# An LSTM layer followed by a convolution and state-space scan layer

A Trainium2 kernel in Tile, and a series of changes to it. Each change is traced through the code, then its result is given.

The kernel loads the LSTM weights into `wraw`, splits each of eight chunks into scaled F16 high and low parts, and keeps TensorE busy meanwhile with `warm` matmuls into `fps[1]`. The loop over `t` then runs one LSTM step per trip, with `h_mm`, `bias_mm` and `x_mm` on TensorE and two `Chain` halves whose operations are issued by `ORDER` on VectorE and ScalarE. Each half passes from `Z` and `zp` through `gate`, `u`, `G1` and `tc` to the F16 state in `stat`, which is the stationary operand of the next step's `h_mm`. `Filler` fits the second layer's work (convolution, projections, softplus, scan, output) into gaps and lends out the two `fps` banks. Tile tracks every read and write of a tile and places the semaphores between engines.

## The inputs

The reference program's inputs, by name, type and shape:

~~~text
x: float32 [8, 512, 512]
cond_1024: float32 [8, 512]
L0_cond_Wx: float32 [512, 2048]
L0_cond_Wh: float32 [512, 2048]
L0_cond_b: float32 [2048]
L1_cond_conv_b: float32 [512]
L1_cond_Wp: float32 [512, 128]
L1_cond_bp: float32 [128]
L1_cond_Ws: float32 [512, 64]
L1_cond_bs: float32 [64]
L1_cond_A_log: float32 [64]
L1_cond_dt_log: float32 [64]
L1_cond_Wo: float32 [64, 512]
L1_cond_bo: float32 [512]
~~~

## The kernel

This version passes the check below.

~~~python
from contextlib import ExitStack
import concourse.bass as bass
import concourse.tile as tile
from concourse import mybir
from concourse.masks import make_identity
from concourse._compat import with_exitstack
F16 = mybir.dt.float16
F32 = mybir.dt.float32
I32 = mybir.dt.int32
AF = mybir.ActivationFunctionType
ALU = mybir.AluOpType
AX = mybir.AxisListType
PSUM = bass.MemoryType.PSUM
NB = 8
BLK = 32
NT = BLK * NB
EXP1 = float(1 << 23)
FMAX = 65504.0
ORDER = "TA tA aA gA bA TB vA oA aB gB cA jA tB kA bB oB vB pA mA iA jB cB lA kB pB iB mB lB f f q E"
PE_ORDER = ((0, 0), (0, 1), (1, 0), (0, 2), (0, 3), (1, 1), (1, 2), (1, 3))
DUMMY = 4
TAILD = 14
LN2 = 0.6931471805599453
SC4 = (0.50000000196943715, 0.16666578983769903, 0.10006213430882915, 0.06990354708447671, 0.07043664317052891)
class Filler:
    def __init__(self, banks):
        self.q = {q: [] for q in ("po", "xa", "xd", "pl2", "d2", "al2", "pl", "dve", "al", "sp")}
        self.done = {}
        self.n = 0
        self.banks = banks
        self.free = {i: -10 for i in range(len(banks))}
    def add(self, eng, fn, deps=(), after=-1, gap=1, take=None, give=None, cost=1):
        k = self.n
        self.n += 1
        self.q[eng].append((k, fn, tuple(d for d in deps if d is not None), after, gap, take, give, cost))
        return k
    def _try(self, eng, step):
        q = self.q[eng]
        if not q:
            return 0
        k, fn, deps, after, gap, take, give, cost = q[0]
        if step is not None and step <= after:
            return 0
        for d in deps:
            if d not in self.done or (step is not None and self.done[d] + gap > step):
                return 0
        if take is not None:
            ok = [i for i, f in self.free.items() if step is None or f < step]
            if not ok:
                return 0
            i = min(ok, key=lambda i: self.free[i])
            take["i"], take["b"] = i, self.banks[i]
            del self.free[i]
        q.pop(0)
        fn()
        self.done[k] = -10 if step is None else step
        if give is not None:
            self.free[give["i"]] = self.done[k]
        return cost
    def pop(self, eng, step):
        return self._try(eng, step)
    def drain(self, engs=("po", "xa", "xd", "al2", "d2", "d2", "d2", "pl2", "pl2", "pl", "pl", "dve", "al", "sp"),
              upto=None):
        def more(e):
            return self.q[e] and (upto is None or self.q[e][0][0] <= upto)
        while any([more(e) and self._try(e, None) for e in engs]):
            pass
@with_exitstack
def lstm_conv_ssm_kernel(ctx: ExitStack, tc: tile.TileContext, xT, condT, wx, wh, brow, cbp, wpp, bpp,
                         wsp, bsp, alogp, dtlogp, wop, bop, outT):
    nc = tc.nc
    T = xT.shape[2]
    NBLK = T // BLK
    l1blocks = [(i * BLK, BLK, 0) for i in range(NBLK - 1)] + [(T - 32, 16, 4), (T - 16, 8, 4), (T - 8, 8, 2)]
    v, s, pe, sp = nc.vector, nc.scalar, nc.tensor, nc.sync
    cp = ctx.enter_context(tc.tile_pool(name="cp", bufs=1))
    st = ctx.enter_context(tc.tile_pool(name="st", bufs=2))
    pp = ctx.enter_context(tc.tile_pool(name="pp", bufs=1, space=PSUM))
    xbuf = [cp.tile([128, 4, NT], F32, name=f"x{i}") for i in range(4)]
    wb = [[cp.tile([128, 4, 4, 512], F16, name=f"w{m}{p}") for p in "hl"] for m in "hx"]
    wraw = cp.tile([128, 8, 2048], F32, name="wraw")
    def carve(slot, off, shape, parts=128):
        n = 1
        for d in shape:
            n *= d
        a = wraw[0:parts, slot, off:off + n]
        if len(shape) == 2:
            a = a.rearrange("p (a b) -> p a b", a=shape[0])
        elif len(shape) == 3:
            a = a.rearrange("p (a b c) -> p a b c", a=shape[0], b=shape[1])
        return a
    ms = tc.manual_schedule()
    ms.__enter__()
    def const(src, name, q=sp):
        t = cp.tile(list(src.shape), F32, name=name)
        q.dma_start(t, src)
        return t
    def load_x(n, t0=0, t1=BLK):
        if n < NBLK:
            sp.dma_start(xbuf[n % 4][:, :, t0 * NB:t1 * NB],
                         xT[:, :, n * BLK + t0:n * BLK + t1, :].rearrange("p k t b -> p k (t b)"))
    seq = [(m, k) for k in range(4) for m in range(2)]
    for c, (m, k) in enumerate(seq):
        for q in range(2):
            sp.dma_start(wraw[:, c, 1024 * q:1024 * q + 1024],
                         (wh, wx)[m][:, k, 2 * q:2 * q + 2].rearrange("p q c -> p (q c)"))
        if c == 0:
            cond = const(condT, "cond", s)
            braw = cp.tile([64, 512], F32, name="braw")
            nc.gpsimd.memset(braw, 0.0)
            s.dma_start(braw[0:4], brow)
            s.dma_start(braw[32:36], brow)
            al2 = cp.tile([64, 2], F32, name="al2")
            s.dma_start(al2[:, 0:1], alogp)
            s.dma_start(al2[:, 1:2], dtlogp)
        if c == 1:
            load_x(0, 0, 16)
    load_x(0, 16, BLK)
    load_x(1)
    cb, wp, bp = const(cbp, "cb"), const(wpp, "wp"), const(bpp, "bp")
    ws, bs, wo, bo = const(wsp, "ws"), const(bsp, "bs"), const(wop, "wo"), const(bop, "bo")
    hb = [cp.tile([128, 4, BLK, NB], F32, name=f"hb{i}") for i in range(2)]
    stat = [cp.tile([128, 4, 32], F16, name=f"stat{i}") for i in range(2)]
    xs = [cp.tile([128, 4, BLK // 2, 32], F16, name=f"xs{i}") for i in range(2)]
    xc = cp.tile([128, 4, NT], F32, name="xc")
    gate = [[cp.tile([128, 128], F32, name=f"gate{h}{i}") for i in range(4)] for h in range(2)]
    seen = cp.tile([128, 1], F32, name="seen")
    x2b = [cp.tile([128, 4, 7 * NB + NT], F32, name=f"x2b{i}") for i in range(3)]
    hpb = [[pp.tile([128, 512], F32, name=f"hp{h}{i}") for i in range(2)] for h in range(2)]
    hp = [[t[:, 0:256] for t in r] for r in hpb]
    zp = [pp.tile([128, 64], F32, name=f"zp{i}") for i in range(2)]
    fps = [pp.tile([128, 2 * NT], F32, name=f"fps{i}") for i in range(2)]
    ident = cp.tile([128, 128], F32, name="ident")
    make_identity(nc, ident)
    bmov = cp.tile([128, 512], F16, name="bmov")
    nc.gpsimd.memset(bmov, 0.0)
    bst = cp.tile([128, 4, 32], F16, name="bst")
    v.memset(bst, 0.0)
    for j in range(2):
        v.scalar_tensor_tensor(bst[:, :, 16 * j:16 * j + 8], ident[:, 0:4].unsqueeze(2).to_broadcast([128, 4, 8]), 2048.0,
                               ident[:, 32:36].unsqueeze(2).to_broadcast([128, 4, 8]), op0=ALU.mult, op1=ALU.add)
    for t in x2b:
        nc.gpsimd.memset(t, 0.0)
    for i in range(2):
        v.memset(stat[i], 0.0)
    for h in range(2):
        for i in range(4):
            v.memset(gate[h][i], 0.0)
    hln2 = cp.tile([128, 1], F32, name="hln2")
    v.memset(hln2, LN2 / 2)
    half = cp.tile([128, 1], F32, name="half")
    v.memset(half, 0.5)
    def softplus_act(a, e, x):
        s.activation(e, a, AF.Exp, scale=-1.0)
        s.activation(a, a, AF.Tanh, scale=0.5, bias=hln2[0:64])
        s.activation(x, a, AF.Square, scale=-0.5, bias=half[0:64])
    def softplus_dve(a, e, x, r, p):
        return [lambda: v.tensor_scalar(p, x, SC4[4], SC4[3], op0=ALU.mult, op1=ALU.add),
                lambda: v.scalar_tensor_tensor(e, a, 1.0, e, op0=ALU.add, op1=ALU.mult),
                lambda: v.tensor_tensor(p, p, x, op=ALU.mult),
                lambda: v.scalar_tensor_tensor(p, p, SC4[2], x, op0=ALU.add, op1=ALU.mult),
                lambda: v.scalar_tensor_tensor(p, p, SC4[1], x, op0=ALU.add, op1=ALU.mult),
                lambda: v.scalar_tensor_tensor(p, p, SC4[0], e, op0=ALU.add, op1=ALU.mult),
                lambda: v.tensor_tensor(r, r, p, op=ALU.add)]
    dect = {}
    for L in sorted(set(L for _, L, _ in l1blocks)):
        dect[L] = cp.tile([64, NB, L], F32, name=f"dect{L}")
        v.memset(dect[L], 0.0)
    carry = cp.tile([64, NB], F32, name="carry")
    v.memset(carry, 0.0)
    sp2 = [cp.tile([64, 2], F32, name=f"sp2{i}") for i in range(5)]
    s.activation(sp2[0], al2, AF.Abs)
    softplus_act(*sp2[0:3])
    dt = sp2[3][:, 1:2]
    dec = cp.tile([64, 1], F32, name="dec")
    decay = [lambda: v.tensor_scalar(sp2[3], al2, 0.0, None, op0=ALU.max), *softplus_dve(*sp2),
             lambda: v.tensor_tensor(dec, sp2[3][:, 0:1], dt, op=ALU.mult),
             lambda: v.tensor_scalar(dec, dec, -1.0, 1.0, op0=ALU.mult, op1=ALU.add)]
    for d in dect.values():
        decay.append(lambda d=d: v.tensor_scalar(d[:, :, 1:], d[:, :, 1:], dec, None, op0=ALU.add))
    s2 = cp.tile([128, 8, 2], F32, name="s2")
    sq = cp.tile([128, 8], F32, name="sq")
    SW = cp.tile([128, 8, 2], F32, name="sw")
    SX = cp.tile([128, 8], F32, name="sx")
    RH = cp.tile([128, 4], F32, name="rh")
    shm = cp.tile([128, 4, 8], F32, name="shm")
    junk = cp.tile([128, 1024], F16, name="junk")
    wpart = lambda w, g: w.rearrange("p (q h c) -> p q h c", h=2, c=256)[:, :, :, 64 * (g == 0):64 + 192 * (g == 0)]
    CLS = (0, 1)
    def norm(c):
        for q in range(2):
            s.activation(junk, wraw[:, c, 1024 * q:1024 * q + 1024], AF.Square, accum_out=s2[:, c, q:q + 1])
    def scales(c):
        m, k = seq[c]
        i = slice(c, c + 1)
        v.tensor_tensor(sq[:, i], s2[:, c, 0:1], s2[:, c, 1:2], op=ALU.add)
        v.tensor_single_scalar(sq.bitcast(I32)[:, i], sq.bitcast(I32)[:, i], 0x7F000000, op=ALU.bitwise_and)
        for j in range(2):
            v.tensor_scalar(SW.bitcast(I32)[:, c, j:j + 1], sq.bitcast(I32)[:, i], -0.5, (196 - j) * EXP1,
                            op0=ALU.mult, op1=ALU.add)
        v.tensor_scalar(SX.bitcast(I32)[:, i], SW.bitcast(I32)[:, c, 0:1], -1.0, 254 * EXP1, op0=ALU.mult, op1=ALU.add)
        if m == 0:
            v.tensor_scalar(SX[:, i], SX[:, i], 32768.0, None, op0=ALU.min)
            v.tensor_scalar(shm[:, k], SX[:, i].to_broadcast([128, 8]), 0.5, None, op0=ALU.mult)
            v.tensor_scalar(RH.bitcast(I32)[:, k:k + 1], SX.bitcast(I32)[:, i], -1.0, 254 * EXP1,
                            op0=ALU.mult, op1=ALU.add)
    def hi(eng, c, g, q=slice(0, 4)):
        m, k = seq[c]
        dst = wpart(wb[m][0][:, k].rearrange("p q c -> p (q c)"), g)[:, q]
        src = wpart(wraw[:, c], g)[:, q]
        sc = SW[:, c, 1 - g:2 - g]
        if eng is s:
            s.activation(dst, src, AF.Copy, scale=sc)
        else:
            eng.tensor_scalar(dst, src, sc, None, op0=ALU.mult)
    def lo(c, g):
        m, k = seq[c]
        for h in range(2):
            w = [wpart(wb[m][p][:, k].rearrange("p q c -> p (q c)"), g)[:, :, h] for p in range(2)]
            v.scalar_tensor_tensor(w[1], wpart(wraw[:, c], g)[:, :, h], SW[:, c, 1 - g:2 - g], w[0],
                                   op0=ALU.mult, op1=ALU.subtract)
    def split(eng, c, src, dst, tmp):
        eng.tensor_scalar(tmp, src, SX[:, c:c + 1], None, op0=ALU.mult)
        eng.tensor_scalar(tmp, tmp, FMAX, -FMAX, op0=ALU.min, op1=ALU.max)
        eng.tensor_copy(dst[0], tmp)
        eng.tensor_tensor(dst[1], tmp, dst[0], op=ALU.subtract)
    def x_parts(n, k, t0=0, t1=BLK):
        pr = lambda a: a[:, k, t0 * NB:t1 * NB].rearrange("p (m j b) -> p m j b", j=2, b=NB)
        st_ = xs[n % 2][:, k, t0 // 2:t1 // 2].rearrange("p m (j r) -> p m j r", j=2)
        return pr(xbuf[n % 4]), pr(xc), (st_[:, :, :, 0:8], st_[:, :, :, 8:16])
    def stationary(eng, c):
        m, k = seq[c]
        if m:
            src, tmp, dst = x_parts(0, k, 0, 12)
        else:
            src, tmp, dst = cond[:, k], xc[:, k, 248:256], (stat[0][:, k, 0:8], stat[0][:, k, 8:16])
        split(eng, c, src, dst, tmp)
    def warm(n, w):
        for _ in range(n):
            pe.matmul(fps[1][:, 0:256], ident, w, start=True, stop=True)
    def bias_mm(P, h):
        for q in range(4):
            pe.matmul(hp[h][P % 2][32 * q:32 * q + 32, :], bst[:, q], bmov[:, 256 * h:256 * h + 256],
                      start=True, stop=False, tile_position=(0, 32 * q), skip_group_check=True)
    def x_mm(P, h, ks):
        S = xs[P // (BLK // 2) % 2]
        for k in ks:
            for W in wb[1]:
                for q in range(4):
                    pe.matmul(hp[h][P % 2][32 * q:32 * q + 32, :], S[:, k, P % (BLK // 2)],
                              W[:, k, q, 256 * h:256 * h + 256],
                              start=False, stop=False, tile_position=(0, 32 * q), skip_group_check=True)
    def h_mm(t, h, ks):
        S = stat[t % 2]
        o = 16 * (t % 2)
        for k in ks:
            for wi, W in enumerate(wb[0]):
                for q in range(4):
                    pe.matmul(hp[h][(t // 2) % 2][32 * q:32 * q + o + 16, :], S[:, k, 0:o + 16],
                              W[:, k, q, 256 * h:256 * h + 256],
                              start=False, stop=(k == 3 and wi == 1),
                              tile_position=(0, 32 * q), skip_group_check=True)
    b2 = cp.tile([64, 512], F32, name="b2")
    for g, f in ((0, 0.5), (1, 1.0)):
        w = [a.rearrange("p (h c) -> p h c", c=256)[:, :, 64 * (g == 0):64 + 192 * (g == 0)] for a in (b2, braw)]
        nc.gpsimd.tensor_scalar(w[0], w[1], f, None, op0=ALU.mult)
    nc.gpsimd.tensor_scalar(bmov[0:64], b2, 1.0 / 2048, None, op0=ALU.mult)
    v.scalar_tensor_tensor(bmov[32:64], bmov[32:64], -2048.0, b2[32:64], op0=ALU.mult, op1=ALU.add)
    for h in range(2):
        bias_mm(0, h)
    for c, (m, k) in enumerate(seq):
        norm(c)
        warm(DUMMY, wraw[:, c, 1024:1280])
        scales(c)
        if c:
            for g in CLS:
                lo(c - 1, g)
        if c < 7:
            if m:
                hi(nc.gpsimd, c, 0)
                hi(nc.gpsimd, c, 1)
            else:
                hi(s, c, 0)
                hi(nc.gpsimd, c, 1)
            stationary(nc.gpsimd, c)
        else:
            hi(nc.gpsimd, c, 1)
            hi(s, c, 0, slice(0, 2))
            hi(v, c, 0, slice(2, 4))
            stationary(v, c)
            for g in CLS:
                lo(c, g)
    for k in range(4):
        for h in range(2):
            h_mm(0, h, (k,))
        for h in range(2):
            x_mm(0, h, (k,))
    cv = carve(0, 0, (4, NT))
    e, w, x = (carve(0, 1024 + 256 * i, (NT,), 64) for i in range(3))
    lt = [[carve(1, 1024 * i + 256 * j, (NT,), 64) for j in range(4)] + [carve(2, 1024 * i, (4, NT))] for i in range(2)]
    fl = Filler(fps)
    for f in decay:
        fl.add("dve", f)
    wpj = wraw[:, 3:5].rearrange("p s c -> p (s c)").rearrange("p (j k c) -> p j k c", j=8, k=4)
    bpc = cp.tile([128, 1], F32, name="bpc")
    bk0 = {}
    for k in range(4):
        last = fl.add("pl", lambda k=k: pe.matmul(bk0["b"][:, 0:1], wp[:, k], cb[:, k:k + 1], start=k == 0, stop=k == 3),
                      take=bk0 if k == 0 else None)
    fl.add("al", lambda: s.activation(bpc, bk0["b"][:, 0:1], AF.Identity, bias=bp), deps=(last,), gap=0, give=bk0)
    for k in range(4):
        for j in range(8):
            fl.add("al", lambda k=k, j=j: s.activation(wpj[:, j, k], wp[:, k], AF.Copy, scale=cond[:, k, j:j + 1]))
    xlast = {}
    def add_x(n, t0=0, after=-1):
        for k in range(4):
            src, tmp, dst = x_parts(n, k, t0)
            c = 2 * k + 1
            def f(src=src, tmp=tmp, c=c):
                nc.gpsimd.tensor_scalar(tmp, src, SX[:, c:c + 1], None, op0=ALU.mult)
                nc.gpsimd.tensor_scalar(tmp, tmp, FMAX, -FMAX, op0=ALU.min, op1=ALU.max)
            a = fl.add("po", f, deps=(xlast.get((n - 1, k)),), after=after)
            a = fl.add("xa", lambda tmp=tmp, dst=dst: s.activation(dst[0], tmp, AF.Copy), deps=(a,), after=after)
            xlast[n, k] = fl.add("xd", lambda tmp=tmp, dst=dst: v.tensor_tensor(dst[1], tmp, dst[0], op=ALU.subtract),
                                 deps=(a,), after=after)
    hist = []
    def add_l1(i, t0, L, pk):
        n, r0 = divmod(t0, BLK)
        N = L * NB
        A = t0 + L - 1
        X, Xp = x2b[i % 3], x2b[(i + 2) % 3]
        H0 = 7 * NB
        Lp = l1blocks[i - 1][1] if i else 0
        p1 = hist[-1] if i else {}
        p2 = hist[-2] if i > 1 else {}
        me = {}
        hist.append(me)
        u, ab, rl, C, o = lt[i % 2]
        unit, cost = max(N / 128, 1), N / 300 + 0.15
        kk = 1
        free = hist[-4].get("out") if i > 2 else None
        halo = None
        if i:
            halo = fl.add("al", lambda: s.activation(X[:, :, 0:H0], Xp[:, :, Lp * NB:Lp * NB + H0], AF.Copy),
                          deps=(p1["x2"], free), after=A)
        x2 = []
        for k in range(0, 4, kk):
            def f(k=k):
                v.scalar_tensor_tensor(X[:, k:k + kk, H0:H0 + N],
                                       hb[n % 2][:, k:k + kk, r0:r0 + L, :].rearrange("p k t b -> p k (t b)"), RH[:, k:k + 1],
                                       xbuf[n % 4][:, k:k + kk, r0 * NB:r0 * NB + N], op0=ALU.mult, op1=ALU.add)
            x2 += [fl.add("dve", f, deps=(free,), after=A, cost=kk * cost)] * kk
        me["x2"] = x2[-1]
        cvd = {}
        for j in range(8):
            for k in range(pk, 4):
                def f(k=k, j=j):
                    src = X[:, k, j * NB:j * NB + N]
                    if j:
                        v.scalar_tensor_tensor(cv[:, k, 0:N], src, cond[:, k, j:j + 1], cv[:, k, 0:N],
                                               op0=ALU.mult, op1=ALU.add)
                    elif pk:
                        s.activation(cv[:, k, 0:N], src, AF.Copy, scale=cond[:, k, 0:1])
                    else:
                        s.activation(cv[:, k, 0:N], src, AF.Identity, bias=cb[:, k:k + 1], scale=cond[:, k, 0:1])
                deps = (halo, x2[k], p1.get("proj")) if j == 0 else (cvd[k],) if j == 1 else ()
                cvd[k] = fl.add("dve" if j else "al", f, after=A, deps=deps, cost=cost)
        bk = {}
        for k in range(4):
            def f(k=k, bk=bk):
                pe.matmul(bk["b"][0:64, 0:N], ws[:, k], X[:, k, H0:H0 + N], start=k == 0, stop=k == 3)
            last = fl.add("pl", f, deps=(x2[k], p2.get("u")), after=A, take=bk if k == 0 else None, cost=unit)
        fl.add("al", lambda bk=bk: s.activation(u[:, 0:N], bk["b"][0:64, 0:N], AF.Identity, bias=bs),
               deps=(last,), gap=0, give=bk)
        bk = {}
        mms = [(wpj[:, j, k], X[:, k, j * NB:j * NB + N], (halo, x2[k])) for k in range(pk) for j in range(8)]
        mms += [(wp[:, k], cv[:, k, 0:N], (cvd[k],)) for k in range(pk, 4)]
        for m, (w_, r_, deps) in enumerate(mms):
            def f(m=m, w_=w_, r_=r_, bk=bk):
                pe.matmul(bk["b"][:, 0:N], w_, r_, start=m == 0, stop=m == len(mms) - 1)
            last = fl.add("pl", f, deps=deps, after=A, take=None if m else bk, cost=unit)
        me["proj"] = last
        b = bpc if pk else bp
        def act1(bk=bk):
            s.activation(ab[:, 0:N], bk["b"][0:64, 0:N], AF.Abs, bias=b[0:64])
            s.activation(rl[:, 0:N], bk["b"][0:64, 0:N], AF.Relu, bias=b[0:64])
        def act2(bk=bk):
            softplus_act(ab[:, 0:N], e[:, 0:N], x[:, 0:N])
            s.activation(C[:, 0:N], bk["b"][64:128, 0:N], AF.Tanh, bias=b[64:128])
        last = fl.add("al2", act1, deps=(last, p2.get("wo")), gap=0)
        last = fl.add("al2", act2, deps=(last, p1.get("y")), give=bk)
        for f in softplus_dve(ab[:, 0:N], e[:, 0:N], x[:, 0:N], rl[:, 0:N], w[:, 0:N]):
            fl.add("d2", f, deps=(last,), cost=cost)
        def tb(a):
            return a[:, 0:N].rearrange("p (t b) -> p t b", b=NB)
        def bt(a):
            return a[:, 0:N].rearrange("p (b t) -> p t b", b=NB)
        me["u"] = fl.add("d2", lambda: v.scalar_tensor_tensor(bt(e), tb(rl), dt, tb(u), op0=ALU.mult, op1=ALU.mult),
                         cost=cost)
        fl.add("d2", lambda: v.scalar_tensor_tensor(bt(e)[:, 0], carry, dec, bt(e)[:, 0],
                                                    op0=ALU.mult, op1=ALU.add), cost=0.3)
        fl.add("d2", lambda: v.tensor_tensor_scan(w[:, 0:N], dect[L].rearrange("p b t -> p (b t)"), e[:, 0:N], 0.0,
                                                  op0=ALU.mult, op1=ALU.add), cost=cost)
        fl.add("d2", lambda: v.tensor_copy(carry, bt(w)[:, L - 1]), cost=0.2)
        me["y"] = y = fl.add("d2", lambda: v.tensor_tensor(tb(C), tb(C), bt(w), op=ALU.mult), cost=cost)
        kb = min(2 * NT // N, 4)
        for k0 in range(0, 4, kb):
            bk = {}
            for k in range(k0, k0 + kb):
                def f(k=k, bk=bk):
                    pe.matmul(bk["b"][:, k % kb * N:k % kb * N + N], wo[:, k], C[:, 0:N], start=True, stop=True)
                me["wo"] = last = fl.add("pl2", f, deps=(y,), take=None if k % kb else bk, cost=unit)
            for k in range(k0, k0 + kb):
                def g(k=k, bk=bk):
                    v.scalar_tensor_tensor(o[:, k, 0:N], bk["b"][:, k % kb * N:k % kb * N + N], bo[:, k:k + 1],
                                           X[:, k, H0:H0 + N], op0=ALU.add, op1=ALU.add)
                me["out"] = fl.add("d2", g, deps=(last,), gap=0, give=bk if k == k0 + kb - 1 else None, cost=cost)
        fl.add("sp", lambda: sp.dma_start(outT[:, :, t0:t0 + L, :].rearrange("p k t b -> p k (t b)"), o[:, :, 0:N]),
               deps=(me["out"],))
    add_x(0, 12)
    class Chain:
        def __init__(self, t, half):
            h = half
            self.o = 16 * (t % 2)
            self.S = stat[(t + 1) % 2][:, 2 * h:2 * h + 2, 16 - self.o:32 - self.o]
            self.G, self.Gn = gate[h][t % 4], gate[h][(t + 1) % 4]
            self.P, self.zp = hp[h][(t // 2) % 2], zp[h]
            self.hf = hb[(t // BLK) % 2][:, 2 * h:2 * h + 2, t % BLK, :]
            self.shm = shm[:, 2 * h:2 * h + 2].rearrange("p k b -> p (k b)")
            self.Z = st.tile([128, 8, 32], F32, tag=f"Z{h}", name=f"Z{t}_{h}")
            self.zo = st.tile([128, 16], F32, tag=f"zo{h}", name=f"zo{t}_{h}")
            self.u = st.tile([128, 2, 16], F32, tag=f"u{h}", name=f"u{t}_{h}")
            self.G1 = st.tile([128, 16], F32, tag=f"G1{h}", name=f"G1{t}_{h}")
            self.tc = st.tile([128, 16], F32, tag=f"tc{h}", name=f"tc{t}_{h}", bufs=4)
        def T(self):
            v.transpose(self.Z[:, 0:6].rearrange("p g r -> p (g r)"), self.P[:, 0:192])
        def t(self):
            v.transpose(self.Z[:, 6:8].rearrange("p g r -> p (g r)"), self.P[:, 192:256])
        def a(self):
            o = self.o
            v.tensor_tensor(self.zp[:, 0:48].rearrange("p (g b) -> p g b", b=8),
                            self.Z[:, 0:6, o:o + 8], self.Z[:, 0:6, o + 8:o + 16], op=ALU.add)
        def b(self):
            o = self.o
            v.tensor_tensor(self.zo.rearrange("p (g b) -> p g b", b=8),
                            self.Z[:, 6:8, o:o + 8], self.Z[:, 6:8, o + 8:o + 16], op=ALU.add)
        def g(self):
            s.activation(self.G[:, 0:48], self.zp[:, 0:48], AF.Tanh)
        def o_(self):
            s.activation(self.G[:, 48:64], self.zo, AF.Tanh)
        def v(self):
            v.scalar_tensor_tensor(self.u, self.G[:, 16:48].rearrange("p (a s) -> p a s", a=2), 1.0,
                                   self.G.rearrange("p (a s) -> p a s", a=2)[:, :, 0:16], op0=ALU.add, op1=ALU.mult)
        def c(self):
            v.scalar_tensor_tensor(self.zp[:, 48:64], self.u[:, 1], 0.5, self.u[:, 0], op0=ALU.mult, op1=ALU.add)
        def k(self):
            s.activation(self.tc, self.zp[:, 48:64], AF.Tanh, scale=0.5)
        def p(self):
            s.activation(self.Gn[:, 64:80], self.zp[:, 48:64], AF.Copy)
        def j(self):
            v.scalar_tensor_tensor(self.G1, self.G[:, 48:64], 1.0, self.shm, op0=ALU.add, op1=ALU.mult)
        def i(self):
            v.tensor_tensor(self.S[:, :, 0:8], r8(self.G1), r8(self.tc), op=ALU.mult)
        def m(self):
            v.tensor_tensor(self.hf, r8(self.G1), r8(self.tc), op=ALU.mult)
        def l(self):
            v.tensor_tensor(self.S[:, :, 8:16], self.hf, self.S[:, :, 0:8], op=ALU.subtract)
    def dummy(n):
        for _ in range(n):
            pe.matmul(fps[min(fl.free)][:, 0:256], wb[0][1][:, 0, 0, 0:128], wb[0][0][:, 0, 0, 0:256], start=True, stop=True)
    def r8(a):
        return a.rearrange("p (k b) -> p k b", b=8)
    nl1 = 0
    for t in range(T):
        n, r = divmod(t, BLK)
        if r == 0:
            assert all(h["x2"] in fl.done for h, (b0, *_) in zip(hist, l1blocks) if b0 < t - BLK)
            load_x(n + 2)
            if n + 1 < NBLK:
                add_x(n + 1, 0, t)
        if nl1 < len(l1blocks) and l1blocks[nl1][0] + l1blocks[nl1][1] <= t:
            add_l1(nl1, *l1blocks[nl1])
            nl1 += 1
        if t:
            for h, k in PE_ORDER:
                h_mm(t, h, (k,))
        P = t // 2 + 1
        if 2 * P < T:
            assert P < 6 or all( xlast[2 * P // BLK, k] in fl.done for k in range(4))
            bias_mm(P, t % 2)
            x_mm(P, t % 2, range(4))
        room = 1 if 2 * P < T else 4
        while room > 0:
            cost = fl.pop("pl2", t) or fl.pop("pl", t)
            room -= cost
            if not cost:
                break
        fl.pop("po", t)
        ch = {"A": Chain(t, 0), "B": Chain(t, 1)}
        for op in ORDER.split():
            if op == "f":
                left = 1
                while left > 0.3:
                    got = fl.pop("xd", t) or fl.pop("d2", t) or fl.pop("dve", t)
                    left -= got or 1
            elif op == "q":
                if t % 2:
                    s.activation(seen, ch["B"].tc[:, 0:1], AF.Copy)
            elif op == "E":
                for _ in range(2):
                    fl.pop("xa", t) or fl.pop("al2", t) or fl.pop("al", t)
            else:
                getattr(ch[op[1]], "o_" if op[0] == "o" else op[0])()
        fl.pop("sp", t)
    dummy(TAILD)
    while nl1 < len(l1blocks):
        add_l1(nl1, *l1blocks[nl1])
        nl1 += 1
    fl.drain(("al2", "d2", "d2", "d2", "pl", "pl", "dve", "al"))
    fl.drain()
    assert not any(fl.q.values())
    ms.__exit__(None, None, None)
def layout(x, cond, Wx, Wh, b, cb, Wp, bp, Ws, bs, Al, dl, Wo, bo):
    import numpy as np
    def rows(w):
        w = w.reshape(4, 4, 32, -1)
        return np.ascontiguousarray(w.transpose(0, 2, 1, 3).reshape(128, 4, -1))
    order = [3, 3, 0, 0, 1, 1, 2, 2] * 2
    chunk = [0, 1] * 4 + [2, 3] * 4
    T = x.shape[1]
    gx = rows(Wx).reshape(128, 4, 4, 4, 4, 32)
    gh = rows(Wh).reshape(128, 4, 4, 4, 4, 32)
    gb = b.reshape(4, 4, 4, 32)
    wx = np.stack([gx[:, :, g, :, k, :] for g, k in zip(order, chunk)], 3).reshape(128, 4, 4, 512)
    wh = np.stack([gh[:, :, g, :, k, :] for g, k in zip(order, chunk)], 3).reshape(128, 4, 4, 512)
    bb = np.stack([gb[g, :, k, :] for g, k in zip(order, chunk)], 1).reshape(4, 512)
    xT = rows(x.transpose(2, 1, 0).reshape(512, T * 8)).reshape(128, 4, T, 8)
    cT = rows(cond.T)
    wo = Wo.reshape(64, 4, 4, 32).transpose(0, 2, 1, 3).reshape(64, 4, 128)
    c1 = lambda a: np.ascontiguousarray(a.reshape(-1, 1))
    d = dict(xT=xT, condT=cT, wx=wx, wh=wh, brow=bb, cb=rows(cb)[:, :, 0], wp=rows(Wp), bp=c1(bp),
             ws=rows(Ws), bs=c1(bs), alog=c1(Al), dtlog=c1(dl), wo=wo, bo=rows(bo)[:, :, 0])
    return {k: np.ascontiguousarray(a) for k, a in d.items()}
def unlayout(o, T):
    import numpy as np
    return np.ascontiguousarray(o.reshape(4, 32, 4, T, 8).transpose(4, 3, 0, 2, 1).reshape(8, T, 512))
def kernel(x, cond_1024, L0_cond_Wx, L0_cond_Wh, L0_cond_b, L1_cond_conv_b, L1_cond_Wp, L1_cond_bp,
           L1_cond_Ws, L1_cond_bs, L1_cond_A_log, L1_cond_dt_log, L1_cond_Wo, L1_cond_bo):
    import numpy as _np
    import concourse.bacc as _bacc
    import concourse.tile as _tile
    from concourse import mybir as _mybir
    from concourse.bass_utils import run_bass_kernel_spmd as _run
    ins = layout(*(_np.asarray(a) for a in (
        x, cond_1024, L0_cond_Wx, L0_cond_Wh, L0_cond_b, L1_cond_conv_b, L1_cond_Wp, L1_cond_bp,
        L1_cond_Ws, L1_cond_bs, L1_cond_A_log, L1_cond_dt_log, L1_cond_Wo, L1_cond_bo)))
    T = x.shape[1]
    nc = _bacc.Bacc("TRN2", target_bir_lowering=False, num_devices=1)
    arrays, args = {}, []
    for name, a in ins.items():
        arrays[f"in_{name}_dram"] = a
        args.append(nc.dram_tensor(f"in_{name}_dram", a.shape, _mybir.dt.from_np(a.dtype), kind="ExternalInput").ap())
    args.append(nc.dram_tensor("out_0_dram", (128, 4, T, 8), F32, kind="ExternalOutput").ap())
    with _tile.TileContext(nc) as tc:
        lstm_conv_ssm_kernel(tc, *args)
    r = _run(nc, [arrays], core_ids=[0])
    return unlayout(r.results[0]["out_0_dram"], T)
~~~

## The check

Each version is built for the chip and then run in the instruction-level simulator with its race detector on. The run must end, and the outputs must be finite and agree with the reference within bounds. A version can fail by a data race (a PSUM bank conflict among them), a semaphore race, a deadlock, NaN or inf, wrong values, a read of memory that it has not written, or a refusal by the build. The simulator fills memory that was never written with NaN and refuses most reads of bytes that still belong to an earlier tile. Tile gives a tile its slot at its first write; tiles of one tag take their slots in the order in which the code first writes them, while other ready work may be reordered; a deadlock over slots is found when the kernel is built.

## Change 1, to the kernel above

~~~diff
--- before.py
+++ after.py
@@ -16,7 +16,7 @@
 NT = BLK * NB
 EXP1 = float(1 << 23)
 FMAX = 65504.0
-ORDER = "TA tA aA gA bA TB vA oA aB gB cA jA tB kA bB oB vB pA mA iA jB cB lA kB pB iB mB lB f f q E"
+ORDER = "TA tA aA gA bA TB vA oA aB gB cA jA tB kA bB oB vB pA mA iA jB cB lA kB pB iB mB lB f f E"
 PE_ORDER = ((0, 0), (0, 1), (1, 0), (0, 2), (0, 3), (1, 1), (1, 2), (1, 3))
 DUMMY = 4
 TAILD = 14
@@ -123,8 +123,7 @@
     stat = [cp.tile([128, 4, 32], F16, name=f"stat{i}") for i in range(2)]
     xs = [cp.tile([128, 4, BLK // 2, 32], F16, name=f"xs{i}") for i in range(2)]
     xc = cp.tile([128, 4, NT], F32, name="xc")
-    gate = [[cp.tile([128, 128], F32, name=f"gate{h}{i}") for i in range(4)] for h in range(2)]
-    seen = cp.tile([128, 1], F32, name="seen")
+    gate = [[cp.tile([128, 128], F32, name=f"gate{h}{i}") for i in range(2)] for h in range(2)]
     x2b = [cp.tile([128, 4, 7 * NB + NT], F32, name=f"x2b{i}") for i in range(3)]
     hpb = [[pp.tile([128, 512], F32, name=f"hp{h}{i}") for i in range(2)] for h in range(2)]
     hp = [[t[:, 0:256] for t in r] for r in hpb]
@@ -143,8 +142,7 @@
         nc.gpsimd.memset(t, 0.0)
     for i in range(2):
         v.memset(stat[i], 0.0)
-    for h in range(2):
-        for i in range(4):
+        for h in range(2):
             v.memset(gate[h][i], 0.0)
     hln2 = cp.tile([128, 1], F32, name="hln2")
     v.memset(hln2, LN2 / 2)
@@ -423,7 +421,7 @@
             h = half
             self.o = 16 * (t % 2)
             self.S = stat[(t + 1) % 2][:, 2 * h:2 * h + 2, 16 - self.o:32 - self.o]
-            self.G, self.Gn = gate[h][t % 4], gate[h][(t + 1) % 4]
+            self.G, self.Gn = gate[h][t % 2], gate[h][(t + 1) % 2]
             self.P, self.zp = hp[h][(t // 2) % 2], zp[h]
             self.hf = hb[(t // BLK) % 2][:, 2 * h:2 * h + 2, t % BLK, :]
             self.shm = shm[:, 2 * h:2 * h + 2].rearrange("p k b -> p (k b)")
@@ -431,7 +429,7 @@
             self.zo = st.tile([128, 16], F32, tag=f"zo{h}", name=f"zo{t}_{h}")
             self.u = st.tile([128, 2, 16], F32, tag=f"u{h}", name=f"u{t}_{h}")
             self.G1 = st.tile([128, 16], F32, tag=f"G1{h}", name=f"G1{t}_{h}")
-            self.tc = st.tile([128, 16], F32, tag=f"tc{h}", name=f"tc{t}_{h}", bufs=4)
+            self.tc = st.tile([128, 16], F32, tag=f"tc{h}", name=f"tc{t}_{h}")
         def T(self):
             v.transpose(self.Z[:, 0:6].rearrange("p g r -> p (g r)"), self.P[:, 0:192])
         def t(self):
@@ -503,9 +501,6 @@
                 while left > 0.3:
                     got = fl.pop("xd", t) or fl.pop("d2", t) or fl.pop("dve", t)
                     left -= got or 1
-            elif op == "q":
-                if t % 2:
-                    s.activation(seen, ch["B"].tc[:, 0:1], AF.Copy)
             elif op == "E":
                 for _ in range(2):
                     fl.pop("xa", t) or fl.pop("al2", t) or fl.pop("al", t)
~~~

The change removes the `q` step and `seen`, cuts each half's `gate` buffers from four to two, and gives `tc` the pool's default two slots. Two things are to be checked: whether ScalarE's writes by `g`, `o_` and `p` into a reused `gate` buffer follow every VectorE read from its earlier use, and whether `k` refills a `tc` slot only after `i` and `m` of two steps earlier have read it.

`v` of step t reads columns 0:48 and 64:80 of `gate[h][t % 2]`, and `j` reads 48:64. The next writers of that buffer are `p` of step t + 1, on 64:80, then `g` and `o_` of step t + 2, on 0:48 and 48:64. All three descend from `h_mm(t + 1, ...)` through `P`, `Z` and `zp` or `zo`. Its stationary operand is filled by `i` and `l` of step t, and `i` needs `G1` from `j` and `tc` from `k`, which follows `c`, `u` and so `v`. Each link is a read after a write that Tile orders, so both readers have ended before any of the writers starts.

`k` of step t takes the slot of step t - 2. That slot's readers are `i`, which fills `self.S[:, :, 0:8]`, and `m`, which fills `hf`; `l` turns `hf` into `self.S[:, :, 8:16]`. `h_mm` of step t - 1 reads both, and `k` of step t lies downstream of it. One live tile per half fits two slots, and no line reads the removed `seen`.

Verdict: it passes the check.

Result: the version passed the check.

## Change 2, on top of change 1

~~~diff
--- before.py
+++ after.py
@@ -429,7 +429,7 @@
             self.zo = st.tile([128, 16], F32, tag=f"zo{h}", name=f"zo{t}_{h}")
             self.u = st.tile([128, 2, 16], F32, tag=f"u{h}", name=f"u{t}_{h}")
             self.G1 = st.tile([128, 16], F32, tag=f"G1{h}", name=f"G1{t}_{h}")
-            self.tc = st.tile([128, 16], F32, tag=f"tc{h}", name=f"tc{t}_{h}")
+            self.tc = st.tile([128, 16], F32, tag=f"tc{h}", name=f"tc{t}_{h}", bufs=4)
         def T(self):
             v.transpose(self.Z[:, 0:6].rearrange("p g r -> p (g r)"), self.P[:, 0:192])
         def t(self):
~~~

The change gives the `tc` tiles four slots per half again, while `gate` stays at two buffers and the `q` step stays absent. Two things are to be checked: whether ScalarE's reuse of a `tc` slot after four steps is ordered behind its earlier accesses without `q`, and whether every write into `gate[h][(t + 1) % 2]` follows the VectorE reads of step `t - 1`.

`k` of step t is the first write of its `tc` tile and takes the slot of step t - 4. The earlier accesses are `k`, `i` and `m` of that step, and Tile releases a slot only after all of them. `i` and `m` read `tc`; `i` fills `self.S[:, :, 0:8]`, and `l` fills `self.S[:, :, 8:16]` from the `hf` of `m`. `h_mm` of step t - 3 consumes both, and three more such steps lead to `c` and `k` of step t. The slot is therefore idle when it is refilled, with no part played by `q`, whose target `seen` no line reads.

`gate[h][(t + 1) % 2]` is the buffer that `v` and `j` of step t - 1 read. `p` of step t rewrites columns 64:80, and `g` and `o_` of step t + 1 rewrite 0:64. `p` needs `c`, `v`, `g` and `a` of step t, hence `h_mm(t, ...)`, whose stationary `i` wrote from `G1` of `j` and from `tc`, which descends from `v`. The reads of step t - 1 have ended first.

Verdict: it passes the check.

Result: the version passed the check.

## Change 3, to the kernel above

~~~diff
--- before.py
+++ after.py
@@ -143,8 +143,7 @@
         nc.gpsimd.memset(t, 0.0)
     for i in range(2):
         v.memset(stat[i], 0.0)
-    for h in range(2):
-        for i in range(4):
+        for h in range(2):
             v.memset(gate[h][i], 0.0)
     hln2 = cp.tile([128, 1], F32, name="hln2")
     v.memset(hln2, LN2 / 2)
@@ -431,7 +430,7 @@
             self.zo = st.tile([128, 16], F32, tag=f"zo{h}", name=f"zo{t}_{h}")
             self.u = st.tile([128, 2, 16], F32, tag=f"u{h}", name=f"u{t}_{h}")
             self.G1 = st.tile([128, 16], F32, tag=f"G1{h}", name=f"G1{t}_{h}")
-            self.tc = st.tile([128, 16], F32, tag=f"tc{h}", name=f"tc{t}_{h}", bufs=4)
+            self.tc = st.tile([128, 16], F32, tag=f"tc{h}", name=f"tc{t}_{h}")
         def T(self):
             v.transpose(self.Z[:, 0:6].rearrange("p g r -> p (g r)"), self.P[:, 0:192])
         def t(self):
~~~

The change clears only the first two of the four `gate` buffers of each half and gives `tc` two slots, keeping the `q` step. Two things are to be checked: whether every column that `v` and `j` read from `gate[h][2]` and `gate[h][3]` has been written earlier, and whether `i`, `m` and the `q` copy into `seen` finish reading a `tc` slot before `k` refills it.

`self.G.rearrange("p (a s) -> p a s", a=2)[:, :, 0:16]` selects columns 0:16 and 64:80, so `v` reads 0:48 and 64:80 and `j` reads 48:64. In step 2, `gA` writes 0:48 of `gate[0][2]` before `vA` and `oA` writes 48:64 before `jA`, and `ORDER` does the same for half B. Columns 64:80 come from `p` of step 1, through `gate[h][(t + 1) % 4]`. For `gate[h][3]` the writers are `g` and `o_` of step 3 and `p` of step 2. Columns 80:128 are never read. Only `gate[h][0]` needs zeros, for the first cell state, and it is still cleared.

`k` of step t refills the slot of step t - 2. `i` and `m` of that step feed `stat`, `m` by way of `hf` and `l`; `h_mm(t - 1, ...)` reads it, and `k` of step t descends from that. `q` reads half B's tile in odd steps on ScalarE, ahead of `kB` of t + 2, on a queue the Trainium skill's PSUM page calls strict FIFO. Tile's release of the slot counts this reader too.

Verdict: it passes the check.

Result: the version passed the check.

## Change 4, to the kernel above

~~~diff
--- before.py
+++ after.py
@@ -16,9 +16,9 @@
 NT = BLK * NB
 EXP1 = float(1 << 23)
 FMAX = 65504.0
-ORDER = "TA tA aA gA bA TB vA oA aB gB cA jA tB kA bB oB vB pA mA iA jB cB lA kB pB iB mB lB f f q E"
+ORDER = "TA tA aA gA bA TB vA oA aB gB cA jA tB kA bB oB vB pA mA iA jB cB lA kB pB iB mB lB f f E"
 PE_ORDER = ((0, 0), (0, 1), (1, 0), (0, 2), (0, 3), (1, 1), (1, 2), (1, 3))
-DUMMY = 4
+DUMMY = 8
 TAILD = 14
 LN2 = 0.6931471805599453
 SC4 = (0.50000000196943715, 0.16666578983769903, 0.10006213430882915, 0.06990354708447671, 0.07043664317052891)
~~~

The change drops `q` from `ORDER`, so `seen` is never written, and doubles the `warm` matmuls per weight chunk from four to eight. Two things are to be checked: whether the four-deep reuse of `tc` and `gate` remains ordered without the ScalarE read that `q` issued, and whether what `warm` leaves in `fps[1]` is overwritten before any filler reads that bank.

With four `gate` buffers, `g` and `o_` of step t rewrite columns last read by `v` and `j` of step t - 4, and `p` rewrites 64:80 last read by `v` of step t - 3. `k` refills the `tc` slot that `i` and `m` of step t - 4 read. Within a step `v` leads through `u`, `c` and `k` to `tc`; `i` takes `tc` and the `G1` of `j` into `stat`, and `m` reaches `stat` by `hf` and `l`. `h_mm` of the next step reads `stat`, and its `P` feeds that step's `g`, `o_`, `k` and `p`. So every reader ended steps ahead of the refill. `q` only wrote `seen`, which no line reads.

`warm` now issues 8 × 8 = 64 matmuls into `fps[1][:, 0:256]`, all from finite F32 operands that Tile orders behind the writes that fill them. A filler that takes the bank writes each column it later reads with a matmul whose flag is `start=k == 0`, `start=m == 0` or `start=True`. The Trainium skill's PSUM page says such a first matmul overwrites instead of adding.

Verdict: it passes the check.

Result: the version passed the check.

## Change 5, on top of change 3

~~~diff
--- before.py
+++ after.py
@@ -16,7 +16,7 @@
 NT = BLK * NB
 EXP1 = float(1 << 23)
 FMAX = 65504.0
-ORDER = "TA tA aA gA bA TB vA oA aB gB cA jA tB kA bB oB vB pA mA iA jB cB lA kB pB iB mB lB f f q E"
+ORDER = "TA tA aA gA bA TB vA oA aB gB cA jA tB kA bB oB vB pA mA iA jB cB lA kB pB iB mB lB f f E"
 PE_ORDER = ((0, 0), (0, 1), (1, 0), (0, 2), (0, 3), (1, 1), (1, 2), (1, 3))
 DUMMY = 4
 TAILD = 14
@@ -430,7 +430,7 @@
             self.zo = st.tile([128, 16], F32, tag=f"zo{h}", name=f"zo{t}_{h}")
             self.u = st.tile([128, 2, 16], F32, tag=f"u{h}", name=f"u{t}_{h}")
             self.G1 = st.tile([128, 16], F32, tag=f"G1{h}", name=f"G1{t}_{h}")
-            self.tc = st.tile([128, 16], F32, tag=f"tc{h}", name=f"tc{t}_{h}")
+            self.tc = st.tile([128, 16], F32, tag=f"tc{h}", name=f"tc{t}_{h}", bufs=4)
         def T(self):
             v.transpose(self.Z[:, 0:6].rearrange("p g r -> p (g r)"), self.P[:, 0:192])
         def t(self):
~~~

The change returns `tc` to four slots and removes `q` from `ORDER`, leaving `seen` unwritten and only two of each half's four `gate` buffers cleared. Two things are to be checked: whether `g`, `o_` and `p` write every column read from `gate[h][2]` and `gate[h][3]` beforehand, and whether ScalarE's reuse of `tc` slots and `gate` buffers is ordered without the `q` read.

`v` reads columns 0:48 and 64:80 of its buffer and `j` reads 48:64; columns 80:128 have no reader. `gate[h][2]` is first read in step 2: `v` comes after `g` wrote 0:48 in that step and `p` of step 1 wrote 64:80 through `self.Gn`, and `j` comes after `o_` wrote 48:64. `gate[h][3]` gets the same columns from `g` and `o_` of step 3 and `p` of step 2. The one zero that the mathematics needs in `gate` is the initial cell state in `gate[h][0]`, and that buffer is cleared.

`k` of step t reuses the `tc` slot of step t - 4, read by `i` and `m`; `g` and `o_` reuse the `gate` buffer of that step, and `p` that of step t - 3. `i` and `l` put those results in `stat`, with `m` supplying `hf`, `j` supplying `G1`, and `v` leading through `u`, `c` and `k` to `tc`. The following `h_mm` reads `stat`, and each later `g`, `o_`, `k` and `p` descends from it. These reads after writes order every refill, and none passes through `seen`.

Verdict: it passes the check.

Result: the version passed the check.

## Change 6, on top of change 1

~~~diff
--- before.py
+++ after.py
@@ -235,7 +235,7 @@
         split(eng, c, src, dst, tmp)
     def warm(n, w):
         for _ in range(n):
-            pe.matmul(fps[1][:, 0:256], ident, w, start=True, stop=True)
+            pe.matmul(fps[1][:, 0:256], w[0][:, 0:128], w[1], start=True, stop=True)
     def bias_mm(P, h):
         for q in range(4):
             pe.matmul(hp[h][P % 2][32 * q:32 * q + 32, :], bst[:, q], bmov[:, 256 * h:256 * h + 256],
@@ -268,7 +268,7 @@
         bias_mm(0, h)
     for c, (m, k) in enumerate(seq):
         norm(c)
-        warm(DUMMY, wraw[:, c, 1024:1280])
+        warm(DUMMY, (wraw[:, c].bitcast(F16)[:, 0:256],) * 2)
         scales(c)
         if c:
             for g in CLS:
~~~

The change makes each `warm` matmul take both operands from the first 256 half-words of `wraw[:, c]` viewed as F16, instead of `ident` and an F32 slice. Two things are to be checked: whether the bitcast view covers only bytes already loaded into that chunk, and whether any non-finite product left in `fps[1]` is overwritten by a `start=True` matmul before anything reads it.

`wraw[:, c].bitcast(F16)[:, 0:256]` covers bytes 0 to 511 of slot `c`, which are F32 words 0 to 127. The load with `q` equal to 0 fills words 0 to 1023, so every byte is loaded, and `norm(c)` reads the same words as F32. As F16, each weight becomes two half-words. The high one holds the sign and the top five exponent bits, which are all ones only from 2^121 upward. The low one holds mantissa bits 0 to 15, and bits 10 to 14 of these become an F16 exponent. One pattern in 32 sets all five, and nearly all of those are NaN. Of 128 × 256 = 32,768 half-words 16,384 are low ones, so about 512 are non-finite.

The first `warm` matmul, at `c` equal to 0, takes this view as its moving operand and meets these NaNs in `wraw` itself. The product itself would reach no output: no line reads it in `fps[1]`, and the Trainium skill's PSUM page states that a first matmul overwrites. The check's simulator rejects the NaN operand before that.

Verdict: it produces NaN or inf.

Result: the version produced NaN or inf.

~~~text
NonfiniteError: wraw_72 has 485 nan elements, 1.4801025390625%
~~~
